# A change to a kernel

A Trainium2 kernel in raw Bass. Each change is traced through the code before it is run; then its result is given, and at the end why.

## The inputs

From the reference program:

~~~python
kernel_name = 'mk_adj_preln_d2_adj_r2_777e24'
~~~

The reference program's inputs, by name, type and shape:

~~~text
x: float32 [128, 128, 512]
adj: float32 [128, 128]
L0_gnn_W_lang: float32 [512, 512]
L0_gnn_W_grav: float32 [512, 512]
L0_gnn_W_V: float32 [512, 512]
L0_gnn_W_O: float32 [512, 512]
L0_gnn_gate_logit: float32 []
L0_gnn_log_sigma: float32 []
L1_gnn_bias: float32 [512]
~~~

## The kernel

This version passes the check below. Parts that the changes do not touch are left out, as marked.

~~~python
from contextlib import ExitStack
import concourse.bass as bass
from concourse import mybir
ALU = mybir.AluOpType
ACT = mybir.ActivationFunctionType
AX = mybir.AxisListType
F32 = mybir.dt.float32
F32R = mybir.dt.float32r
P = 128
GB = 4
SLOTS = 3
BANKS = 4
EPS_LN = 1e-5
EPS = 1e-8
def gnn_pair(nc, x, adj, w_lang, w_grav, w_v, w_o, gate_logit, log_sigma, bias, out):
    B, N, D = x.shape
    assert N == P and B % GB == 0 and D % P == 0 and D <= 512 and D // P == GB
    C = D // P
    NG = B // GB
    TRI = [(a, c) for a in range(C) for c in range(a + 1)]
    SUM, DIFF, SQ, DIFF4, VAR_IN, NEG_MEAN, VAR_BETWEEN, VAR, RSTD, SHIFT = range(10)
    LN_STEPS = 10
    LAST_STEPS = 7
    RN_STEPS = 2
    blk = {ac: n for n, ac in enumerate(TRI)}
    G_USES = 2 * C
    SETUP = C
    PER = G_USES + GB + 2 * GB + GB
    def first_use(i):
        return SETUP + GB + PER * i
    HI_PER = G_USES + 2 * GB
    def first_hi(i):
        return SETUP + GB + HI_PER * i + (C if not isinstance(i, int) or i else 0)
    x_g = x.rearrange("(g b) n d -> g n b d", b=GB)
    out_g = out.rearrange("(g b) n d -> g b n d", b=GB)
    with ExitStack() as ctx:
        def sb(name, shape, dt=F32):
            return ctx.enter_context(nc.sbuf_tensor(name, shape, dt))
        def sem(name):
            return ctx.enter_context(nc.semaphore(name))
        x_ring = sb("x_ring", [P, SLOTS, GB, D])
        h = sb("h", [P, GB, D])
        hT = [sb(f"hT_{s}", [P, C, GB, P], F32R) for s in ("hi", "lo")]
        y = [sb(f"y_{s}", [P, C, GB, 2, P], F32R) for s in ("hi", "lo")]
        Lw = [sb(f"Lw_{s}", [P, 2, len(TRI), P], F32R) for s in ("hi", "lo")]
        MT = [sb(f"MT_{s}", [P, C, D], F32R) for s in ("hi", "lo")]
        v = [sb(f"v_{s}", [P, GB, D], F32R) for s in ("hi", "lo")]
        chain = sb("chain", [P, 3, GB, 2, P])
        P_sb, diag, A = (chain[:, n] for n in range(3))
        K = sb("K", [P, GB, P])
        KT = [sb(f"KT_{s}", [P, GB, P], F32R) for s in ("hi", "lo")]
        x2 = sb("x2", [P, GB, D])
        x_out = sb("x_out", [P, GB, D])
        h2f = sb("h2f", [P, GB, D])
        h2 = [sb(f"h2_{s}", [P, GB, D], F32R) for s in ("hi", "lo")]
# ... lines 56 to 61 left out
        A2 = [sb(f"A2_{s}", [P, P], F32R) for s in ("hi", "lo")]
# ... lines 63 to 73 left out
        sqc = sb("sqc", [P, GB])
        rn = sb("rn", [P, 2, GB])
        rn_lg = rn[:, :, :].rearrange("p l b -> p b l")
        rn_cols = sb("rn_cols", [P, P, GB])
        wr = sb("wr", [P, GB, 2])
        deg = sb("deg", [P, 4, GB, 2])
        raw_l = x2[:, :, :]
        raw_g = h2f[:, :, :]
        raw_v = x_ring[:, SLOTS - 1]
        raw_o = chain[:, 0:2].rearrange("p a b l m -> p (a b l m)").rearrange("p (c n) -> p c n", c=C)
        y_rows = [w[:, :, :, :, :].rearrange("p c b l m -> p (c b l m)").rearrange("p (q n) -> p q n", n=D)
                  for w in y]
        wl_parts = [w[:, 0:C] for w in y_rows]
# ... lines 87 to 89 left out
        rn_dram = nc.dram_tensor("rn_dram", [P, GB], F32).ap()
        ring = ctx.enter_context(nc.psum_tensor("ring", [P, BANKS, 512], F32))
        p_ps = ctx.enter_context(nc.psum_tensor("p_ps", [P, GB, 2, P], F32))
        r_ps = ctx.enter_context(nc.psum_tensor("r_ps", [P, GB, P], F32))
        kt_ps = ctx.enter_context(nc.psum_tensor("kt_ps", [P, GB, P], F32))
        def bank(use):
            return ring[:, use % BANKS]
        side = [p_ps[:, 0:2].rearrange("p b l m -> p (b l m)"), p_ps[:, 2:4].rearrange("p b l m -> p (b l m)"),
# ... lines 98 to 106 left out
        drained = sem("drained")
        hi_ready = sem("hi_ready")
        setup_mm = sem("setup_mm")
        t_done, g_done, p_done, v_done = sem("t_done"), sem("g_done"), sem("p_done"), sem("v_done")
        pt_done, r_done, kt_done, kv_done, l1_done = (
            sem("pt_done"), sem("r_done"), sem("kt_done"), sem("kv_done"), sem("l1_done"))
        h_ready = sem("h_ready")
# ... lines 114 to 123 left out
        deg_step = sem("deg_step")
        k_ready = sem("k_ready")
        kt_split = sem("kt_split")
        h2_split = sem("h2_split")
        ln1_step, ln2_step = sem("ln1_step"), sem("ln2_step")
        h2_split_dve = sem("h2_split_dve")
        ln2_last = sem("ln2_last")
        ln2_rstd = sem("ln2_rstd")
        h2_done = sem("h2_done")
        x2b_ready = sem("x2b_ready")
        diag_ready = sem("diag_ready")
        rn_step = sem("rn_step")
        def passes(hi_lo_lhs, hi_lo_rhs):
            return [(hi_lo_lhs[0], hi_lo_rhs[0]), (hi_lo_lhs[0], hi_lo_rhs[1]), (hi_lo_lhs[1], hi_lo_rhs[0])]
        def wait_for(eng, sem, count):
            if not isinstance(count, int) or count > 0:
                eng.wait_ge(sem, count)
        block = ctx.enter_context(nc.Block())
        @block.sync
        def _(sp):
            def load_x(g):
                sp.dma_start(x_ring[:, bass.ds(g % SLOTS, 1)].rearrange("p s b d -> p (s b) d"),
                             x_g[bass.ds(g, 1)].rearrange("g n b d -> (g n) b d")).then_inc(x_loaded, 16)
            def store_out(g, use):
                for b in range(GB):
                    sp.wait_ge(drained, use + b + 1)
                    sp.dma_start(out_g[bass.ds(g, 1), b].rearrange("g n d -> (g n) d"),
                                 x_out[:, b]).then_inc(out_stored, 16)
            def spread_norms(g):
                sp.wait_ge(rn_step, RN_STEPS * g + 1)
                sp.dma_start(rn_dram, rn[:, 0]).then_inc(rn_stored, 16)
                sp.wait_ge(rn_stored, 16 * g + 16)
                sp.dma_start(rn_cols[:, :, :], rn_dram.unsqueeze(0).to_broadcast([P, P, GB])).then_inc(rn_spread, 16)
            def iteration(i, load=True, store=True, after=True):
                if load:
                    sp.wait_ge(x_loaded, 16 * i + 32)
                    if store:
                        sp.wait_ge(drained, first_use(i) + G_USES + GB)
                    else:
                        sp.wait_ge(w_split, 3 * C)
                    load_x(i + 2)
                if after:
                    spread_norms(i)
                if store:
                    store_out(i - 1, first_use(i) + PER - GB * (1 if after else 2))
            w_rows = w_lang.rearrange("(c p) n -> p c n", p=P)
            for c in range(C):
                sp.dma_start(raw_l[:, c], w_rows[:, c]).then_inc(w_loaded[f"l{c}"], 16)
            sp.dma_start(raw_g, w_grav.rearrange("(c p) n -> p c n", p=P)).then_inc(w_loaded["g"], 16)
            load_x(0)
            sp.dma_start(raw_o, w_o.rearrange("(c p) n -> p c n", p=P)).then_inc(w_loaded["o"], 16)
            sp.dma_start(raw_v, w_v.rearrange("(c p) n -> p c n", p=P)).then_inc(w_loaded["v"], 16)
            sp.wait_ge(x_loaded, 16)
            load_x(1)
            iteration(0, store=False)
            iteration(1)
            with sp.Fori(2, NG - 2) as i:
                iteration(i)
            iteration(NG - 2, load=False)
            iteration(NG - 1, load=False, after=False)
            store_out(NG - 1, first_use(NG))
            sp.wait_ge(out_stored, 16 * GB * NG)
        @block.gpsimd
        def _(pool):
            pool.memset(ident[:, :], 0.0).then_inc(ident_set, 1)
            pool.memset(diag_of[:, :, :], 0.0).then_inc(ident_set, 1)
            pool.memset(off_diag[:, :], 1.0).then_inc(ident_set, 1)
# ... lines 191 to 197 left out
            def std_factors(g, bn, bn_done, t, step):
                pool.wait_ge(bn_done, GB * (g + 1))
                pool.tensor_tensor(t[:, SUM], bn[:, :, 1], bn[:, :, 4], ALU.add).then_inc(step, 1)
                pool.tensor_tensor(t[:, DIFF], bn[:, :, 1], bn[:, :, 4], ALU.subtract).then_inc(step, 1)
                pool.tensor_tensor(t[:, SQ], bn[:, :, 2], bn[:, :, 5], ALU.add).then_inc(step, 1)
                pool.wait_ge(step, LN_STEPS * g + 3)
                pool.tensor_tensor(t[:, DIFF4], t[:, DIFF], quarter[:, :], ALU.mult).then_inc(step, 1)
                pool.tensor_scalar(t[:, VAR_IN], t[:, SQ], 1.0 / D, EPS_LN, ALU.mult, ALU.add).then_inc(step, 1)
                pool.tensor_scalar(t[:, NEG_MEAN], t[:, SUM], -0.5, None, ALU.mult).then_inc(step, 1)
                pool.wait_ge(step, LN_STEPS * g + 4)
                pool.tensor_tensor(t[:, VAR_BETWEEN], t[:, DIFF4], t[:, DIFF], ALU.mult).then_inc(step, 1)
                pool.wait_ge(step, LN_STEPS * g + 7)
                pool.tensor_tensor(t[:, VAR], t[:, VAR_BETWEEN], t[:, VAR_IN], ALU.add).then_inc(step, 1)
                pool.wait_ge(step, LN_STEPS * g + 8)
                pool.tensor_tensor(t[:, RSTD], t[:, VAR], neg_half[:, :], ALU.pow).then_inc(step, 1)
                pool.wait_ge(step, LN_STEPS * g + 9)
                pool.tensor_tensor(t[:, SHIFT], t[:, NEG_MEAN], t[:, RSTD], ALU.mult).then_inc(step, 1)
            def norm1(g):
                wait_for(pool, h_ready, GB * g)
                std_factors(g, bn1, bn1_done, ln1, ln1_step)
            def add_bias(g, b):
                if b == 0:
                    wait_for(pool, out_stored, 16 * GB * g)
                pool.wait_ge(bn2_done, GB * g + b + 1)
                pool.tensor_tensor(x_out[:, b], x2[:, b], bias_sb[:, :], ALU.add).then_inc(x2b_ready, 1)
            def norm2(g):
                std_factors(g, bn2, bn2_done, ln2, ln2_step)
            def h2_lo(g, b):
                pool.wait_ge(h2_hi, GB * g + b + 1)
                pool.tensor_tensor(h2[1][:, b], h2f[:, b], h2[0][:, b].bitcast(F32), ALU.subtract)\
                    .then_inc(h2_split, 1)
            def diagonal(g):
                pool.wait_ge(p_copied, 2 * g + 2)
                wait_for(pool, sq_ready, 2 * g)
                select = diag_of[:, :, :].rearrange("p l m -> p (l m)").unsqueeze(1).to_broadcast([P, GB, 2 * P])
                pool.tensor_tensor(diag.rearrange("p b l m -> p b (l m)"),
                                   P_sb.rearrange("p b l m -> p b (l m)"), select, ALU.mult).then_inc(diag_ready, 1)
            def row_norms(g, steps):
                pool.wait_ge(sq_ready, 2 * g + steps)
                wait_for(pool, k_ready, g)
                pool.tensor_tensor(rn[:, 0], sqc[:, :], neg_half[:, :], ALU.pow).then_inc(rn_step, 1)
                pool.wait_ge(rn_step, RN_STEPS * g + 1)
                pool.tensor_tensor(wr[:, :, :], rn_lg, w8[:, :, :], ALU.mult).then_inc(rn_step, 1)
            def iteration(i, before=True, after=True):
                if after:
                    norm1(i + 1)
                if before:
                    for b in range(GB // 2):
                        add_bias(i - 1, b)
                    norm2(i - 1)
                if after:
                    diagonal(i)
                else:
                    row_norms(i, 3)
                if before:
                    for b in range(GB // 2, GB):
                        add_bias(i - 1, b)
                if after:
                    row_norms(i, 2)
                if before:
                    for b in range(GB):
                        h2_lo(i - 1, b)
# ... lines 260 to 268 left out
            def last_factors(q):
                b0, b1 = q * GB // 2, (q + 1) * GB // 2
                pool.wait_ge(ln2_last, LAST_STEPS * (q + 1))
                pool.tensor_tensor(ln2[:, RSTD, b0:b1], ln2[:, VAR, b0:b1], neg_half[:, b0:b1], ALU.pow)\
                    .then_inc(ln2_rstd, 1)
                pool.wait_ge(ln2_rstd, 2 * q + 1)
                pool.tensor_tensor(ln2[:, SHIFT, b0:b1], ln2[:, NEG_MEAN, b0:b1], ln2[:, RSTD, b0:b1], ALU.mult)\
                    .then_inc(ln2_rstd, 1)
# ... lines 277 to 282 left out
        @block.scalar
        def _(act):
            act.dma_start(gate, gate_logit.unsqueeze(0).to_broadcast([P, 1])).then_inc(consts_loaded, 16)
            act.dma_start(lsig, log_sigma.unsqueeze(0).to_broadcast([P, 1])).then_inc(consts_loaded, 16)
            act.dma_start(adj_sb[:, :], adj).then_inc(consts_loaded, 16)
            act.dma_start(bias_sb[:, :], bias.unsqueeze(0).to_broadcast([P, D])).then_inc(consts_loaded, 16)
            def apply_norm1(g, wait_free=True):
                act.wait_ge(ln1_step, LN_STEPS * (g + 1))
                if wait_free:
                    act.wait_ge(t_done, GB * g)
                for b in range(GB):
                    xb = x_ring[:, bass.ds(g % SLOTS, 1), b].rearrange("p s d -> p (s d)")
                    act.activation(h[:, b], xb, ACT.Relu, bias=ln1[:, SHIFT, b:b + 1],
                                   scale=ln1[:, RSTD, b:b + 1]).then_inc(h_ready, 1)
            def t_hi(g, b, n):
                act.wait_ge(t_done, GB * g + b + 1)
                act.activation(hT[0][:, :, b], bank(n).rearrange("p (c m) -> p c m", c=C), ACT.Copy)\
                   .then_inc(hi_ready, 1)
            def iteration(i, before=True, after=True):
                n = 0
                if before:
                    act.wait_ge(p_done, GB * i)
                for a in range(C):
                    for l in range(2):
                        act.wait_ge(g_done, G_USES * i + n + 1)
                        act.activation(y[0][:, a, :, l], bank(n).rearrange("p (b m) -> p b m", b=GB), ACT.Copy)\
                           .then_inc(hi_ready, 1)
                        n += 1
                        if not before and G_USES - C <= n < G_USES:
                            factor_hi(2 * (n - G_USES + C))
                            factor_hi(2 * (n - G_USES + C) + 1)
                        if before and n == 4:
                            w_g_K_g(i - 1)
                        if before and n == G_USES - 1:
                            kt_copy(i - 1)
                for c in range(C):
                    if not before:
                        act.wait_ge(setup_mm, 3 * C + c + 1)
                        act.activation(MT[0][:, c], bank(n), ACT.Copy).then_inc(hi_ready, 1)
                    n += 1
                if after:
                    apply_norm1(i + 1)
                if before:
                    act.wait_ge(s_ready, i)
                    act.wait_ge(diag_ready, i)
                for half in range(2):
                    act.wait_ge(p_done, GB * i + 2 * half + 2)
                    act.activation(P_sb[:, 2 * half:2 * half + 2], p_ps[:, 2 * half:2 * half + 2], ACT.Copy)\
                       .then_inc(p_copied, 1)
                if not after:
                    shift(i, 2)
                if before:
                    h2_full(i - 1, 0)
                    h2_full(i - 1, 1)
                    act.wait_ge(kv_done, GB * i)
                for b in range(GB):
                    if not after and b == 1:
                        exponentials(i)
                    act.wait_ge(v_done, GB * i + b + 1)
                    act.activation(v[0][:, b], bank(n), ACT.Copy).then_inc(hi_ready, 1)
                    n += 1
                    if after:
                        t_hi(i + 1, b, n)
                        n += 1
                    if not after and b == GB - 2:
                        w_g_K_g(i)
                    if before and b < 3:
                        for q in range(2 * b, 2 * b + 2):
                            (h2_full if b == 0 else h2_copy)(i - 1, q + 2 if b == 0 else q - 2)
                    if b == 0 and after:
                        shift(i, 1)
                if after:
                    exponentials(i)
            def h2_full(g, b, last=False):
                if last:
                    act.wait_ge(ln2_rstd, 2 * (1 + b // (GB // 2)))
                elif b == 0:
                    act.wait_ge(ln2_step, LN_STEPS * (g + 1))
                if b == 0:
                    wait_for(act, h2_split, GB * g)
                act.activation(h2f[:, b], x2[:, b], ACT.Relu, bias=ln2[:, SHIFT, b:b + 1],
                               scale=ln2[:, RSTD, b:b + 1]).then_inc(h2_done, 1)
            def h2_copy(g, b):
                act.wait_ge(h2_done, GB * g + b + 1)
                if b == 0:
                    wait_for(act, l1_done, GB * g)
                act.activation(h2[0][:, b], h2f[:, b], ACT.Copy).then_inc(h2_hi, 1)
            def shift(g, parts):
                act.wait_ge(sq_ready, 2 * g + parts)
                for b in range(GB):
                    e = act.activation(P_sb[:, b, 1], P_sb[:, b, 1], ACT.Identity, bias=sq[:, b, 1:2])
                e.then_inc(p_shifted, 1)
            def exponentials(g):
                act.wait_ge(s_ready, g + 1)
                act.activation(A[:, :, 1], A[:, :, 1], ACT.Exp, scale=inv_sig2).then_inc(exp_done, 1)
            def w_g_K_g(g):
                act.wait_ge(deg_step, 5 * g + 5)
                wait_for(act, kt_done, g)
                for b in range(GB):
                    e = act.activation(K[:, b], A[:, b, 1], ACT.Copy, scale=deg[:, 3, b, 1:2])
                e.then_inc(tg_ready, 1)
            def kt_copy(g):
                act.wait_ge(kt_done, g + 1)
                wait_for(act, kv_done, GB * g)
                act.activation(KT[0][:, :, :], kt_ps[:, :, :], ACT.Copy).then_inc(kt_hi, 1)
            def weight_hi(parts, raw, c, loaded):
                act.wait_ge(loaded, 16)
                act.activation(parts[0][:, c], raw[:, c], ACT.Copy).then_inc(w_hi, 1)
            def factor_hi(q):
                if q < C:
                    weight_hi(wv_parts, raw_v, q, w_loaded["v"])
                else:
                    act.wait_ge(setup_mm, 2 * C + q - C + 1)
                    act.activation(woT_parts[0][:, q - C], side[q - C], ACT.Copy).then_inc(side_hi, 1)
            def lw_hi(l, banks, done):
                for c in range(C):
                    act.wait_ge(setup_mm, C * l + c + 1)
                    for a in range(c, C):
                        e = act.activation(Lw[0][:, l, blk[a, c]], banks[c][:, (a - c) * P:(a - c + 1) * P],
                                           ACT.Copy, scale=0.5 if a == c else 1.0)
                    e.then_inc(done, 1)
            for c in range(C):
                weight_hi(wl_parts, raw_l, c, w_loaded[f"l{c}"])
            for c in range(C):
                weight_hi(wg_parts, raw_g, c, w_loaded["g"])
            lw_hi(0, [bank(c) for c in range(C)], hi_ready)
            act.wait_ge(consts_loaded, 16 * 4)
            act.activation(egate, gate, ACT.Exp, scale=-1.0).then_inc(exp_gate, 1)
            act.activation(sig, lsig, ACT.Exp).then_inc(exp_gate, 1)
            apply_norm1(0, wait_free=False)
            lw_hi(1, side, side_hi)
            for b in range(GB):
                t_hi(0, b, SETUP + b)
            act.wait_ge(a2_step, 1)
            act.activation(A2[0][:, :], adj2[:, :], ACT.Copy).then_inc(a2_hi, 1)
            iteration(0, before=False)
            iteration(1)
            with act.Fori(2, NG - 1) as i:
                iteration(i)
# ... lines 422 to 427 left out
        def _(dve):
            def part(t):
                return t.bitcast(F32)
            def lo(out, ps, hi, n_hi):
                dve.wait_ge(hi_ready, n_hi)
                return dve.tensor_tensor(out, ps, part(hi), ALU.subtract)
            def t_lo(b, n, n_hi):
                return lo(hT[1][:, :, b], bank(n).rearrange("p (c m) -> p c m", c=C), hT[0][:, :, b], n_hi)
            def x_stats(g, b0, b1):
                if b0 == 0:
                    dve.wait_ge(x_loaded, 16 * g + 16)
                    wait_for(dve, ln1_step, LN_STEPS * g)
                for b in range(b0, b1):
                    xb = x_ring[:, bass.ds(g % SLOTS, 1), b].rearrange("p s d -> p (s d)")
                    dve.bn_stats(bn1[:, b], xb).then_inc(bn1_done, 1)
            def similarities(g, last=False):
                if last:
                    dve.wait_ge(r_done, 1)
                else:
                    dve.wait_ge(rn_spread, 16 * g + 16)
                dve.wait_ge(s_ready, g + 1)
                by_col = r_ps[:, :, :] if last else rn_cols[:, :, :].rearrange("p m b -> p b m")
                dve.tensor_tensor(A[:, :, 0], A[:, :, 0], by_col, ALU.mult).then_inc(a_ready, 1)
            maskb = mask[:, :].unsqueeze(1).to_broadcast([P, GB, P])
            def mask_l(g):
                dve.wait_ge(a_ready, 3 * g + 1)
                dve.scalar_tensor_tensor(out=A[:, :, 0], in0=A[:, :, 0], scalar=0.0, in1=maskb,
                                         op0=ALU.max, op1=ALU.mult).then_inc(a_ready, 1)
            def mask_g(g):
                dve.wait_ge(exp_done, g + 1)
                dve.scalar_tensor_tensor(out=A[:, :, 1], in0=A[:, :, 1], scalar=1.0, in1=maskb,
                                         op0=ALU.min, op1=ALU.mult).then_inc(a_ready, 1)
            def row_factors(g):
                dve.wait_ge(a_ready, 3 * g + 3)
                dve.tensor_reduce(deg[:, 0], A, AX.X, ALU.add).then_inc(deg_step, 1)
                dve.wait_ge(deg_step, 5 * g + 1)
                dve.tensor_tensor(deg[:, 1], deg[:, 0], rn_lg, ALU.mult).then_inc(deg_step, 1)
                dve.wait_ge(deg_step, 5 * g + 2)
                dve.tensor_scalar(deg[:, 1], deg[:, 1], EPS, None, ALU.max).then_inc(deg_step, 1)
                dve.wait_ge(deg_step, 5 * g + 3)
                dve.reciprocal(deg[:, 2], deg[:, 1]).then_inc(deg_step, 1)
                dve.wait_ge(deg_step, 5 * g + 4)
                dve.wait_ge(rn_step, RN_STEPS * (g + 1))
                dve.tensor_tensor(deg[:, 3], deg[:, 2], wr[:, :, :], ALU.mult).then_inc(deg_step, 1)
            def combine(g):
                dve.wait_ge(tg_ready, g + 1)
                for b in range(GB):
                    e = dve.scalar_tensor_tensor(out=K[:, b], in0=A[:, b, 0], scalar=deg[:, 3, b, 0:1],
                                                 in1=K[:, b], op0=ALU.mult, op1=ALU.add)
                e.then_inc(k_ready, 1)
            def kt_lo(g):
                dve.wait_ge(kt_hi, g + 1)
                dve.tensor_tensor(KT[1][:, :, :], kt_ps[:, :, :], part(KT[0][:, :, :]), ALU.subtract).then_inc(kt_split, 1)
            def residual(g, n, use, last=False):
                wait_for(dve, h2_done, GB * g)
                wait_for(dve, x2b_ready, GB * g)
                def add(b):
                    xb = x_ring[:, bass.ds(g % SLOTS, 1), b].rearrange("p s d -> p (s d)")
                    dve.wait_ge(kv_done, GB * g + b + 1)
                    dve.tensor_tensor(x2[:, b], bank(n + b), xb, ALU.add).then_inc(drained, 1)
                def stats(b):
                    dve.wait_ge(drained, use + b + 1)
                    dve.bn_stats(bn2[:, b], x2[:, b]).then_inc(bn2_done, 1)
                if last:
                    for b in range(GB):
                        add(b)
                        stats(b)
                        if b % 2 == 1:
                            last_factors(b - 1, b + 1, b // 2 * LAST_STEPS)
                    return
                add(0)
                for b in range(1, GB):
                    add(b)
                    stats(b - 1)
                stats(GB - 1)
            def last_factors(b0, b1, before):
                t = [ln2[:, n, b0:b1] for n in range(LN_STEPS)]
                m0, m1, q0, q1 = (bn2[:, b0:b1, n] for n in (1, 4, 2, 5))
                dve.wait_ge(ln2_step, LN_STEPS * (NG - 1))
                dve.wait_ge(h2_done, GB * (NG - 1))
                dve.wait_ge(bn2_done, GB * (NG - 1) + b1)
                dve.tensor_tensor(t[SUM], m0, m1, ALU.add).then_inc(ln2_last, 1)
                dve.tensor_tensor(t[DIFF], m0, m1, ALU.subtract).then_inc(ln2_last, 1)
                dve.tensor_tensor(t[SQ], q0, q1, ALU.add).then_inc(ln2_last, 1)
                dve.wait_ge(ln2_last, before + 2)
# ... lines 513 to 520 left out
            def h2_lo(g, b):
                dve.wait_ge(h2_hi, GB * g + b + 1)
                dve.tensor_tensor(h2[1][:, b], h2f[:, b], part(h2[0][:, b]), ALU.subtract).then_inc(h2_split_dve, 1)
            def output(g, b, n):
                dve.wait_ge(l1_done, GB * g + b + 1)
                dve.wait_ge(x2b_ready, GB * g + b + 1)
                dve.tensor_tensor(x_out[:, b], bank(n), x_out[:, b], ALU.add).then_inc(drained, 1)
            def iteration(i, before=True, after=True):
                n = 0
                hi = first_hi(i)
                for a in range(C):
                    for l in range(2):
                        hi = hi + 1
                        lo(y[1][:, a, :, l], bank(n).rearrange("p (b m) -> p b m", b=GB), y[0][:, a, :, l], hi)\
                            .then_inc(drained, 1)
                        n += 1
                        if not before and G_USES - C <= n < G_USES:
                            factor_lo(2 * (n - G_USES + C))
                            factor_lo(2 * (n - G_USES + C) + 1)
                        if before and n == 1:
                            mask_g(i - 1)
                        if before and n == 2:
                            row_factors(i - 1)
                        if before and n == 4:
                            combine(i - 1)
                        if n == G_USES - 2:
                            if before and after:
                                x_stats(i + 1, 0, GB // 2)
                            if before:
                                kt_lo(i - 1)
                            if before and after:
                                x_stats(i + 1, GB // 2, GB)
                        if not before and n == G_USES:
                            x_stats(i + 1, 0, GB)
                if before:
                    residual(i - 1, n, first_use(i) + n)
                else:
                    for c in range(C):
                        hi += 1
                        lo(MT[1][:, c], bank(n + c), MT[0][:, c], hi).then_inc(drained, 1)
                n += GB
                if not after:
                    last_chain(i, n, hi)
                    return
                for b in range(GB):
                    hi = hi + 1
                    lo(v[1][:, b], bank(n), v[0][:, b], hi).then_inc(drained, 1)
                    n += 1
                    hi = hi + 1
                    t_lo(b, n, hi).then_inc(drained, 1 if before or b < GB - 1 else 1 + GB)
                    n += 1
                    if b == 0:
                        dve.wait_ge(diag_ready, i + 1)
                        wait_for(dve, rn_step, RN_STEPS * i)
                        wait_for(dve, p_shifted, i)
                        dve.tensor_reduce(sq[:, :, :], diag, AX.X, ALU.add).then_inc(sq_ready, 1)
                        dve.wait_ge(sq_ready, 2 * i + 1)
                        dve.tensor_scalar(sqc[:, :], sq[:, :, 0], EPS * EPS, None, ALU.max).then_inc(sq_ready, 1)
                    if b == 2:
                        sum_s(i)
                if before:
                    for b in range(GB - 1):
                        output(i - 1, b, n + b)
                similarities(i)
                if before:
                    output(i - 1, GB - 1, n + GB - 1)
                mask_l(i)
            def sum_s(g):
                dve.wait_ge(pt_done, g + 1)
                dve.tensor_tensor(A, p_ps[:, :, :, :], P_sb, ALU.add).then_inc(s_ready, 1)
            def last_chain(i, n, hi):
                select = diag_of[:, :, :].rearrange("p l m -> p (l m)").unsqueeze(1).to_broadcast([P, GB // 2, 2 * P])
                dve.wait_ge(rn_step, RN_STEPS * i)
# ... lines 594 to 604 left out
                def v_lo(b):
                    lo(v[1][:, b], bank(n + b), v[0][:, b], hi + b + 1).then_inc(drained, 1)
                v_lo(0)
                sum_s(i)
# ... lines 609 to 620 left out
            def weight_lo(parts, raw, c, n):
                dve.wait_ge(w_hi, n)
                dve.tensor_tensor(parts[1][:, c], raw[:, c], part(parts[0][:, c]), ALU.subtract).then_inc(w_split, 1)
            def factor_lo(q):
                if q < C:
                    weight_lo(wv_parts, raw_v, q, 2 * C + q + 1)
                else:
                    dve.wait_ge(side_hi, q + 1)
                    dve.tensor_tensor(woT_parts[1][:, q - C], side[q - C], part(woT_parts[0][:, q - C]),
                                      ALU.subtract).then_inc(side_split, 1)
            def lw_lo(l, banks, hi_done, done):
                for c in range(C):
                    dve.wait_ge(hi_done, c + 1)
                    for a in range(c, C):
                        e = dve.scalar_tensor_tensor(
                            out=Lw[1][:, l, blk[a, c]], in0=banks[c][:, (a - c) * P:(a - c + 1) * P],
                            scalar=0.5 if a == c else 1.0, in1=part(Lw[0][:, l, blk[a, c]]),
                            op0=ALU.mult, op1=ALU.subtract)
                    e.then_inc(done, 1)
# ... lines 640 to 659 left out
                dve.tensor_copy(w8[:, b], scal[:, 2:4]).then_inc(scalars, 1)
            lw_lo(1, side, side_hi, side_split)
            for b in range(GB):
                t_lo(b, SETUP + b, SETUP + b + 1).then_inc(drained, 1)
            dve.wait_ge(a2_hi, 1)
            dve.tensor_tensor(A2[1][:, :], adj2[:, :], part(A2[0][:, :]), ALU.subtract).then_inc(a2_step, 1)
            iteration(0, before=False)
            iteration(1)
            with dve.Fori(2, NG - 1) as i:
                iteration(i)
            iteration(NG - 1, after=False)
            g = NG - 1
            residual(g, 0, first_use(g) + PER - GB, last=True)
            h2_lo(g, 0)
            for b in range(1, GB):
                h2_lo(g, b)
                output(g, b - 1, b - 1)
            output(g, GB - 1, GB - 1)
        @block.tensor
        def _(pe):
            def free(use):
                wait_for(pe, drained, use - BANKS + 1)
            def transposes_h(g, b, n, use):
                pe.wait_ge(h_ready, GB * g + b + 1)
                free(use)
                for c in range(C):
                    mm = pe.transpose(bank(n)[:, c * P:(c + 1) * P], h[:, b, c * P:(c + 1) * P], ident[:, :])
                mm.then_inc(t_done, 1)
            def product(out, terms):
                for k, (lhsT, rhs) in enumerate(terms):
                    mm = pe.matmul(out, lhsT, rhs, start=(k == 0), stop=(k == len(terms) - 1))
                return mm
            def y_block(a, l, n, use):
                free(use)
                product(bank(n), [t for c in range(a + 1) for t in passes(
                    [w[:, l, blk[a, c]] for w in Lw],
                    [w[:, c].rearrange("p b m -> p (b m)") for w in hT])]).then_inc(g_done, 1)
            def transposes_K(g):
                pe.wait_ge(k_ready, g + 1)
                for b in range(GB):
                    mm = pe.transpose(kt_ps[:, b], K[:, b], ident[:, :])
                mm.then_inc(kt_done, 1)
            def k_v(g, b, n, use):
                free(use)
                product(bank(n), passes([w[:, b] for w in KT], [w[:, b] for w in v])).then_inc(kv_done, 1)
            def layer1(g, b, n, use, last=False):
                if last:
                    pe.wait_ge(h2_split_dve, b + 1)
                else:
                    pe.wait_ge(h2_split, GB * g + b + 1)
                free(use)
                product(bank(n), passes([w[:, :] for w in A2], [w[:, b] for w in h2])).then_inc(l1_done, 1)
            def transposes_rn(g):
                pe.wait_ge(rn_step, RN_STEPS * (g + 1))
                for b in range(GB):
                    mm = pe.transpose(r_ps[:, b], rn[:, 0, b:b + 1].to_broadcast([P, P]), ident[:, :])
                mm.then_inc(r_done, 1)
            def iteration(i, before=True, after=True):
                n, use = 0, first_use(i)
                for a in range(C):
                    for l in range(2):
                        y_block(a, l, n, use + n)
                        n += 1
                        if before and n == G_USES - 1:
                            transposes_K(i - 1)
                        if not before and n == 1:
                            pe.wait_ge(side_split, C)
                if before:
                    pe.wait_ge(kt_split, i)
                    for b in range(GB):
                        k_v(i - 1, b, n + b, use + n + b)
                else:
                    pe.wait_ge(w_split, 3 * C)
                    pe.wait_ge(side_split, 2 * C)
                    for c in range(C):
                        free(use + n + c)
                        product(bank(n + c), [t for e in range(C) for t in passes(
                            [w[:, e, c * P:(c + 1) * P] for w in wv_parts], [w[:, e] for w in woT_parts])])\
                            .then_inc(setup_mm, 1)
                n += GB
                pe.wait_ge(drained, use + G_USES)
                for b in range(GB):
                    product(p_ps[:, b].rearrange("p l m -> p (l m)"), [t for a in range(C) for t in passes(
                        [w[:, a, b] for w in hT],
                        [w[:, a, b].rearrange("p l m -> p (l m)") for w in y])]).then_inc(p_done, 1)
                if not before:
                    pe.wait_ge(drained, use + G_USES + C)
                for b in range(GB):
                    free(use + n)
                    product(bank(n), [t for c in range(C) for t in passes(
                        [w[:, c, b] for w in hT], [w[:, c] for w in MT])]).then_inc(v_done, 1)
                    n += 1
                    if b == (2 if after else 0):
                        pe.wait_ge(p_shifted, i + 1)
                        for k in range(2 * GB):
                            mm = pe.transpose(p_ps[:, k // 2, k % 2], P_sb[:, k // 2, k % 2], ident[:, :])
                        mm.then_inc(pt_done, 1)
                        if not after:
                            transposes_rn(i)
                    if after:
                        transposes_h(i + 1, b, n, use + n)
                        n += 1
                if before:
                    for b in range(GB):
                        if not after and b == GB // 2:
                            transposes_K(i)
                        layer1(i - 1, b, n + b, use + n + b)
            rows = [bank(c) for c in range(C)], side
            for l, parts in enumerate((wl_parts, wg_parts)):
                for e in range(C):
                    pe.wait_ge(w_split, C * l + e + 1)
                    for c in range(C):
                        for k, (lhsT, rhs) in enumerate(passes([w[:, e, c * P:(c + 1) * P] for w in parts],
                                                               [w[:, e, c * P:D] for w in parts])):
                            mm = pe.matmul(rows[l][c][:, 0:D - c * P], lhsT, rhs,
                                           start=(e == 0 and k == 0), stop=(e == C - 1 and k == 2))
                        if e == C - 1:
                            mm.then_inc(setup_mm, 1)
            pe.wait_ge(ident_ready, 4)
            for b in range(GB):
                transposes_h(0, b, SETUP + b, SETUP + b)
            pe.wait_ge(w_loaded["o"], 16)
            for c in range(C):
                pe.wait_ge(side_split, c + 1)
                for q in range(C):
                    mm = pe.transpose(side[c][:, q * P:(q + 1) * P], raw_o[:, q, c * P:(c + 1) * P], ident[:, :])
                mm.then_inc(setup_mm, 1)
            pe.wait_ge(drained, SETUP + GB)
            iteration(0, before=False)
            pe.wait_ge(a2_step, 2)
            iteration(1)
            with pe.Fori(2, NG - 1) as i:
                iteration(i)
            iteration(NG - 1, after=False)
            g = NG - 1
            use = first_use(g) + PER - GB
            pe.wait_ge(kt_split, NG)
            for b in range(GB):
                k_v(g, b, b, use + b)
            for b in range(GB):
                layer1(g, b, b, use + GB + b, last=True)
_INS = ["x", "adj", "L0_gnn_W_lang", "L0_gnn_W_grav", "L0_gnn_W_V", "L0_gnn_W_O",
        "L0_gnn_gate_logit", "L0_gnn_log_sigma", "L1_gnn_bias"]
def kernel(**inputs):
# ... lines 804 to 808 left out
    for name in _INS:
# ... lines 810 to 813 left out
        args.append(nc.dram_tensor(f"in_{name}", a.shape, mybir.dt.from_np(a.dtype), kind="ExternalInput").ap())
    out = nc.dram_tensor("out", arrays["in_x"].shape, F32, kind="ExternalOutput").ap()
# ... lines 816 to 819 left out
~~~

## The check

Each version is built for the chip and then run in the instruction-level simulator with its race detector on. The run must end, and the outputs must be finite and agree with the reference within bounds. A version can fail by a data race, a semaphore race, a deadlock, NaN or inf, wrong values, a read of memory that it has not written, or a refusal by the build. The simulator fills memory that was never written with NaN and refuses most reads of bytes that still belong to an earlier tile.

## Change 1, to the kernel above

~~~diff
--- before.py
+++ after.py
@@ -7,6 +7,7 @@
 F32 = mybir.dt.float32
 F32R = mybir.dt.float32r
 P = 128
+Q = 32
 GB = 4
 SLOTS = 3
 BANKS = 4
@@ -23,12 +24,15 @@
     LAST_STEPS = 7
     RN_STEPS = 2
     blk = {ac: n for n, ac in enumerate(TRI)}
+    NQ = P // Q
+    TURN = 16 * NQ * NQ
+    assert C == NQ
     G_USES = 2 * C
     SETUP = C
-    PER = G_USES + GB + 2 * GB + GB
+    PER = G_USES + GB + GB + GB
     def first_use(i):
         return SETUP + GB + PER * i
-    HI_PER = G_USES + 2 * GB
+    HI_PER = G_USES + GB
     def first_hi(i):
         return SETUP + GB + HI_PER * i + (C if not isinstance(i, int) or i else 0)
     x_g = x.rearrange("(g b) n d -> g n b d", b=GB)
@@ -77,6 +81,8 @@
         rn_cols = sb("rn_cols", [P, P, GB])
         wr = sb("wr", [P, GB, 2])
         deg = sb("deg", [P, 4, GB, 2])
+        h_turned = sb("h_turned", [P, NQ, C * GB * Q])
+        h_blocks = h2f[:, :, :].rearrange("p b d -> p (b d)").rearrange("p (j e) -> p j e", j=NQ)
         raw_l = x2[:, :, :]
         raw_g = h2f[:, :, :]
         raw_v = x_ring[:, SLOTS - 1]
@@ -127,6 +133,8 @@
         h2_split = sem("h2_split")
         ln1_step, ln2_step = sem("ln1_step"), sem("ln2_step")
         h2_split_dve = sem("h2_split_dve")
+        blocks_ready, turned = sem("blocks_ready"), sem("turned")
+        ht_hi, ht_lo = sem("ht_hi"), sem("ht_lo")
         ln2_last = sem("ln2_last")
         ln2_rstd = sem("ln2_rstd")
         h2_done = sem("h2_done")
@@ -138,6 +146,10 @@
         def wait_for(eng, sem, count):
             if not isinstance(count, int) or count > 0:
                 eng.wait_ge(sem, count)
+        def h_columns(b):
+            return h_turned[:, :, :].rearrange("p i (c b q) -> p c b i q", c=C, b=GB)[:, :, b]
+        def hT_columns(part, b):
+            return hT[part][:, :, b].rearrange("p c (i q) -> p c i q", q=Q)
         block = ctx.enter_context(nc.Block())
         @block.sync
         def _(sp):
@@ -154,7 +166,15 @@
                 sp.dma_start(rn_dram, rn[:, 0]).then_inc(rn_stored, 16)
                 sp.wait_ge(rn_stored, 16 * g + 16)
                 sp.dma_start(rn_cols[:, :, :], rn_dram.unsqueeze(0).to_broadcast([P, P, GB])).then_inc(rn_spread, 16)
+            def turn_h(g):
+                sp.wait_ge(blocks_ready, GB * g)
+                for i in range(NQ):
+                    for j in range(NQ):
+                        sp.dma_start(h_turned[j * Q:(j + 1) * Q, i], h_blocks[i * Q:(i + 1) * Q, j])\
+                          .then_inc(turned, 16)
             def iteration(i, load=True, store=True, after=True):
+                if after:
+                    turn_h(i + 1)
                 if load:
                     sp.wait_ge(x_loaded, 16 * i + 32)
                     if store:
@@ -165,7 +185,7 @@
                 if after:
                     spread_norms(i)
                 if store:
-                    store_out(i - 1, first_use(i) + PER - GB * (1 if after else 2))
+                    store_out(i - 1, first_use(i) + PER - GB)
             w_rows = w_lang.rearrange("(c p) n -> p c n", p=P)
             for c in range(C):
                 sp.dma_start(raw_l[:, c], w_rows[:, c]).then_inc(w_loaded[f"l{c}"], 16)
@@ -181,7 +201,7 @@
                 iteration(i)
             iteration(NG - 2, load=False)
             iteration(NG - 1, load=False, after=False)
-            store_out(NG - 1, first_use(NG))
+            store_out(NG - 1, first_use(NG) + GB)
             sp.wait_ge(out_stored, 16 * GB * NG)
         @block.gpsimd
         def _(pool):
@@ -286,18 +306,26 @@
             act.dma_start(lsig, log_sigma.unsqueeze(0).to_broadcast([P, 1])).then_inc(consts_loaded, 16)
             act.dma_start(adj_sb[:, :], adj).then_inc(consts_loaded, 16)
             act.dma_start(bias_sb[:, :], bias.unsqueeze(0).to_broadcast([P, D])).then_inc(consts_loaded, 16)
-            def apply_norm1(g, wait_free=True):
-                act.wait_ge(ln1_step, LN_STEPS * (g + 1))
-                if wait_free:
-                    act.wait_ge(t_done, GB * g)
-                for b in range(GB):
+            def normalize(g, b0):
+                if b0 == 0:
+                    act.wait_ge(ln1_step, LN_STEPS * (g + 1))
+                    if isinstance(g, int) and g == 1:
+                        act.wait_ge(t_done, GB)
+                    elif not isinstance(g, int) or g > 1:
+                        act.wait_ge(blocks_ready, GB * (g - 1))
+                for b in range(b0, b0 + GB // 2):
                     xb = x_ring[:, bass.ds(g % SLOTS, 1), b].rearrange("p s d -> p (s d)")
                     act.activation(h[:, b], xb, ACT.Relu, bias=ln1[:, SHIFT, b:b + 1],
                                    scale=ln1[:, RSTD, b:b + 1]).then_inc(h_ready, 1)
-            def t_hi(g, b, n):
-                act.wait_ge(t_done, GB * g + b + 1)
+            def t_hi(b, n):
+                act.wait_ge(t_done, b + 1)
                 act.activation(hT[0][:, :, b], bank(n).rearrange("p (c m) -> p c m", c=C), ACT.Copy)\
                    .then_inc(hi_ready, 1)
+            def turned_hi(g, b):
+                if b == 0:
+                    act.wait_ge(turned, TURN * g)
+                act.wait_ge(v_done, GB * (g - 1) + b + 1)
+                act.activation(hT_columns(0, b), h_columns(b), ACT.Copy).then_inc(ht_hi, 1)
             def iteration(i, before=True, after=True):
                 n = 0
                 if before:
@@ -315,13 +343,13 @@
                             w_g_K_g(i - 1)
                         if before and n == G_USES - 1:
                             kt_copy(i - 1)
+                        if after and G_USES - 2 <= n < G_USES:
+                            normalize(i + 1, (n - G_USES + 2) * GB // 2)
                 for c in range(C):
                     if not before:
                         act.wait_ge(setup_mm, 3 * C + c + 1)
                         act.activation(MT[0][:, c], bank(n), ACT.Copy).then_inc(hi_ready, 1)
                     n += 1
-                if after:
-                    apply_norm1(i + 1)
                 if before:
                     act.wait_ge(s_ready, i)
                     act.wait_ge(diag_ready, i)
@@ -342,8 +370,7 @@
                     act.activation(v[0][:, b], bank(n), ACT.Copy).then_inc(hi_ready, 1)
                     n += 1
                     if after:
-                        t_hi(i + 1, b, n)
-                        n += 1
+                        turned_hi(i + 1, b)
                     if not after and b == GB - 2:
                         w_g_K_g(i)
                     if before and b < 3:
@@ -360,6 +387,7 @@
                     act.wait_ge(ln2_step, LN_STEPS * (g + 1))
                 if b == 0:
                     wait_for(act, h2_split, GB * g)
+                    act.wait_ge(turned, TURN * (min(g + 2, NG - 1) if isinstance(g, int) else g + 2))
                 act.activation(h2f[:, b], x2[:, b], ACT.Relu, bias=ln2[:, SHIFT, b:b + 1],
                                scale=ln2[:, RSTD, b:b + 1]).then_inc(h2_done, 1)
             def h2_copy(g, b):
@@ -409,10 +437,11 @@
             act.wait_ge(consts_loaded, 16 * 4)
             act.activation(egate, gate, ACT.Exp, scale=-1.0).then_inc(exp_gate, 1)
             act.activation(sig, lsig, ACT.Exp).then_inc(exp_gate, 1)
-            apply_norm1(0, wait_free=False)
+            normalize(0, 0)
+            normalize(0, GB // 2)
             lw_hi(1, side, side_hi)
             for b in range(GB):
-                t_hi(0, b, SETUP + b)
+                t_hi(b, SETUP + b)
             act.wait_ge(a2_step, 1)
             act.activation(A2[0][:, :], adj2[:, :], ACT.Copy).then_inc(a2_hi, 1)
             iteration(0, before=False)
@@ -440,6 +469,16 @@
                 for b in range(b0, b1):
                     xb = x_ring[:, bass.ds(g % SLOTS, 1), b].rearrange("p s d -> p (s d)")
                     dve.bn_stats(bn1[:, b], xb).then_inc(bn1_done, 1)
+            def turn_blocks(g, b):
+                if b == 0 and not (isinstance(g, int) and g < 3):
+                    dve.wait_ge(h2_split, GB * (g - 2))
+                dve.wait_ge(h_ready, GB * g + b + 1)
+                out = h_blocks.rearrange("p j (c b q) -> p c b j q", c=C, b=GB)[:, :, b]
+                dve.transpose(out, h[:, b].rearrange("p (c j q) -> p c j q", c=C, j=NQ)).then_inc(blocks_ready, 1)
+            def turned_lo(g, b):
+                dve.wait_ge(ht_hi, GB * (g - 1) + b + 1)
+                dve.tensor_tensor(hT_columns(1, b), h_columns(b), part(hT_columns(0, b)), ALU.subtract)\
+                   .then_inc(ht_lo, 1)
             def similarities(g, last=False):
                 if last:
                     dve.wait_ge(r_done, 1)
@@ -525,7 +564,7 @@
                 dve.wait_ge(l1_done, GB * g + b + 1)
                 dve.wait_ge(x2b_ready, GB * g + b + 1)
                 dve.tensor_tensor(x_out[:, b], bank(n), x_out[:, b], ALU.add).then_inc(drained, 1)
-            def iteration(i, before=True, after=True):
+            def iteration(i, before=True, after=True, stats=True):
                 n = 0
                 hi = first_hi(i)
                 for a in range(C):
@@ -543,15 +582,12 @@
                             row_factors(i - 1)
                         if before and n == 4:
                             combine(i - 1)
-                        if n == G_USES - 2:
-                            if before and after:
-                                x_stats(i + 1, 0, GB // 2)
-                            if before:
-                                kt_lo(i - 1)
-                            if before and after:
-                                x_stats(i + 1, GB // 2, GB)
-                        if not before and n == G_USES:
-                            x_stats(i + 1, 0, GB)
+                        if after and n >= G_USES - 1:
+                            turn_blocks(i + 1, 2 * (n - G_USES + 1))
+                        if before and n == G_USES - 1:
+                            kt_lo(i - 1)
+                        if after and n >= G_USES - 1:
+                            turn_blocks(i + 1, 2 * (n - G_USES + 1) + 1)
                 if before:
                     residual(i - 1, n, first_use(i) + n)
                 else:
@@ -564,11 +600,10 @@
                     return
                 for b in range(GB):
                     hi = hi + 1
-                    lo(v[1][:, b], bank(n), v[0][:, b], hi).then_inc(drained, 1)
+                    lo(v[1][:, b], bank(n), v[0][:, b], hi)\
+                        .then_inc(drained, 1 if before or b < GB - 1 else 1 + GB)
                     n += 1
-                    hi = hi + 1
-                    t_lo(b, n, hi).then_inc(drained, 1 if before or b < GB - 1 else 1 + GB)
-                    n += 1
+                    turned_lo(i + 1, b)
                     if b == 0:
                         dve.wait_ge(diag_ready, i + 1)
                         wait_for(dve, rn_step, RN_STEPS * i)
@@ -578,6 +613,8 @@
                         dve.tensor_scalar(sqc[:, :], sq[:, :, 0], EPS * EPS, None, ALU.max).then_inc(sq_ready, 1)
                     if b == 2:
                         sum_s(i)
+                    if stats and b >= 2:
+                        x_stats(i + 2, (b - 2) * GB // 2, (b - 1) * GB // 2)
                 if before:
                     for b in range(GB - 1):
                         output(i - 1, b, n + b)
@@ -663,13 +700,15 @@
                 t_lo(b, SETUP + b, SETUP + b + 1).then_inc(drained, 1)
             dve.wait_ge(a2_hi, 1)
             dve.tensor_tensor(A2[1][:, :], adj2[:, :], part(A2[0][:, :]), ALU.subtract).then_inc(a2_step, 1)
+            x_stats(1, 0, GB)
             iteration(0, before=False)
             iteration(1)
-            with dve.Fori(2, NG - 1) as i:
+            with dve.Fori(2, NG - 2) as i:
                 iteration(i)
+            iteration(NG - 2, stats=False)
             iteration(NG - 1, after=False)
             g = NG - 1
-            residual(g, 0, first_use(g) + PER - GB, last=True)
+            residual(g, 0, first_use(NG), last=True)
             h2_lo(g, 0)
             for b in range(1, GB):
                 h2_lo(g, b)
@@ -679,8 +718,8 @@
         def _(pe):
             def free(use):
                 wait_for(pe, drained, use - BANKS + 1)
-            def transposes_h(g, b, n, use):
-                pe.wait_ge(h_ready, GB * g + b + 1)
+            def transposes_h(b, n, use):
+                pe.wait_ge(h_ready, b + 1)
                 free(use)
                 for c in range(C):
                     mm = pe.transpose(bank(n)[:, c * P:(c + 1) * P], h[:, b, c * P:(c + 1) * P], ident[:, :])
@@ -716,6 +755,7 @@
                 mm.then_inc(r_done, 1)
             def iteration(i, before=True, after=True):
                 n, use = 0, first_use(i)
+                wait_for(pe, ht_lo, GB * i)
                 for a in range(C):
                     for l in range(2):
                         y_block(a, l, n, use + n)
@@ -756,9 +796,6 @@
                         mm.then_inc(pt_done, 1)
                         if not after:
                             transposes_rn(i)
-                    if after:
-                        transposes_h(i + 1, b, n, use + n)
-                        n += 1
                 if before:
                     for b in range(GB):
                         if not after and b == GB // 2:
@@ -777,7 +814,7 @@
                             mm.then_inc(setup_mm, 1)
             pe.wait_ge(ident_ready, 4)
             for b in range(GB):
-                transposes_h(0, b, SETUP + b, SETUP + b)
+                transposes_h(b, SETUP + b, SETUP + b)
             pe.wait_ge(w_loaded["o"], 16)
             for c in range(C):
                 pe.wait_ge(side_split, c + 1)
@@ -792,7 +829,7 @@
                 iteration(i)
             iteration(NG - 1, after=False)
             g = NG - 1
-            use = first_use(g) + PER - GB
+            use = first_use(NG)
             pe.wait_ge(kt_split, NG)
             for b in range(GB):
                 k_v(g, b, b, use + b)
~~~

### Trace

1. The hunks, in order.
 - Constants: `Q=32`, `NQ=4`, `TURN=256`, `PER` 24→20, `HI_PER` 16→12.
 - Buffers: new `h_turned` [128,4,512] fp32; `h_blocks` is a view of `h2f`.
 - Semaphores `blocks_ready`, `turned`, `ht_hi`, `ht_lo`; views `h_columns`, `hT_columns`.
 - SP: `turn_h` (16 DMAs), called first in an iteration; `store_out` bases.
 - ACT: `normalize` replaces `apply_norm1`, moved to n=6,7; `turned_hi` replaces the later `t_hi`; `h2_full` gains a `turned` wait.
 - DVE: `turn_blocks`, `turned_lo`, `x_stats` moved one group earlier, `kt_lo` at n=7, Fori split, tail `use`.
 - PE: `ht_lo` wait at the top, per-iteration `transposes_h` removed, tail `use`.

2. Does the two-stage transpose give hT? The Trainium skill's VectorE page says the DVE transposes independent 32×32 blocks. With input viewed `p c j q`, output partition 32i+q, index (j,c,b,r) holds h[node 32i+r, feature 128c+32j+q]. The DMA puts h_blocks[32i+q, j] at h_turned[32j+q, i]. `h_columns` reads (c,i,r) at partition 32j+q, which is feature 128c+32j+q, node 32i+r. `hT_columns` splits the node axis as (i q). The layouts agree. Each DMA moves 32 rows of 512 floats, and the 16 pairs (i,j) cover all of `h_turned`, so no byte is read unwritten.

3. Are the new operands legal? The transpose is SBUF to SBUF, fp32, with three free dims. `turned_lo` has three free dims on `h_columns`; the skill's scalar-operand page describes the two-tensor layout as three 3-D patterns. Both inputs start at partition 0. The subtraction operands are fp32 (`part` bitcasts). Nothing printed forbids fp32 in the transpose; the skill's figure there is for bf16 only, so a small doubt remains.

4. Does the space hold? `h_turned` adds 8192 B per partition. Visible large tensors, in bytes: x_ring 24576, h 8192, hT 16384, y 32768, Lw 20480, MT 16384, v 16384, chain 12288, K 2048, KT 4096, x2 8192, x_out 8192, h2f 8192, h2 16384, A2 1024, rn_cols 2048; sum 197632, plus sqc, rn, wr and deg at 16+32+32+128=208, giving 197840. With the new buffer 206032. The usable space is about 208 KiB, leaving about 6,800. Left-out declarations (ident, diag_of, off_diag, bias, adjacency, mask, small statistics) cannot be totalled; bias is 2048 and six 128-wide fp32 matrices' worth with diag_of doubled about 3584. It appears to fit narrowly, and no printed line shows an overflow.

5. Do the counters match? `drained` per middle iteration: y 8, residual 4, v 4, output 4 = 20 = `PER`. Iteration 0: y 8, MT 4, v 1+1+1+5 = 20. `first_use(0)=8`, `first_use(1)=28`, all multiples of 4, so bank(n) and use stay aligned. `hi_ready`: setup 8; iteration 0 adds 8+4+4=16, so 24 = `first_hi(1)` = 8+12+4. Later iterations add 12. PE's layer1 uses are 16..19, so `first_use(i)+PER-GB` = +16 matches the stores. In the tail, k_v occupies `first_use(NG)`..+3 and outputs start at +4, matching `store_out(NG - 1, first_use(NG) + GB)`. last_chain's middle is left out; its arguments n=12 and hi keep their meaning.

6. Can `turn_blocks` overwrite live `h2f`? For iteration i, g=i+1 and the wait is `h2_split >= GB*(g-2)`. At i=2: g=3, 4, so h2 of group 0 is split. Pool's `h2_lo` itself waited `h2_hi`, so ACT's copy has read too. For i=0 the previous tenant is raw_g, read by ACT then by DVE's own `weight_lo`, which waits `w_hi`. For i=1 the previous tenant is the turn of group 1; its DMAs finished before `turned_hi(1,0)` (turned 256), and `turned_lo(1)` waited `ht_hi`. Closed for first, middle and last (g=NG-1 waits GB*(NG-3)).

7. Can `h2_full` overwrite blocks still being read by DMA? In ACT iteration i, `h2_full(i-1,0)` waits TURN*(i+1), exactly the DMAs of group i+1. At i=NG-1 the `min` gives TURN*(NG-1), the final total. Ordered.

8. Could increments of two turns mix on `turned`? `turn_h(i+2)` waits `blocks_ready` 4(i+2), which follows `turned_lo(i+1)` on DVE, which waits `ht_hi`, after ACT saw the full 256(i+1). The skill's DMA page says only the full 16 per DMA means all data landed; the wait is on the full sum, so intermediate values are never used.

9. Is `h_turned` reused safely? The next writes follow `blocks_ready` for i+2, which needs `h_ready` for i+2, after ACT's y copies, after `g_done`, after PE's `wait_for(pe, ht_lo, GB * i)` at the next trip. All reads by ACT and DVE are behind that chain.

10. hT: `turned_hi(i+1,b)` waits `v_done` 4i+b+1. PE matmuls complete in order, so the earlier y and p products, and v's own reads of hT[:, :, b], are done. `turned_lo` follows `ht_hi`. PE iteration i+1 waits `ht_lo` 4(i+1) before y_block. Closed.

11. h itself: `normalize(g)` waits `t_done` 4 for g=1, else `blocks_ready` 4(g-1), after the DVE read of the old h. `turn_blocks` waits `h_ready` 4g+b+1.

12. Does moving `x_stats` starve or corrupt? `x_stats(i+2)` waits x_loaded 16(i+2)+16; SP issues that load after `turn_h(i+1)` and drained `first_use(i)+12`, reached at residual, before DVE's v loop. At i=0 it waits w_split 12, produced by n=4..5 of DVE. The `ln1_step` wait 10(i+2) means norm1(i+1) has read bn1. Group 1 is covered by `x_stats(1, 0, GB)`, groups 2..NG-1 by trips 0..NG-3; `stats=False` drops NG. The ring slots are i, i+1, i+2 once residual(i-1) has drained.

13. Is there a cycle through the new waits? DVE at n=7 needs ACT's normalize at n=6, then kt_hi from ACT n=7 before normalize b=2,3; DVE n=8 needs those. normalize needs only pool's `norm1(i+1)`, the first pool work of iteration i. Pool's prior `h2_lo(i-2)` comes from ACT's previous iteration. SP's turn follows DVE n=8; ACT waits on it only after all y copies. SP's previous store and norm spread end with DVE iteration i-1. sum_s waits pt_done, then p_shifted, then sq_ready at b=0, which precedes it. No cycle.

14. Weighing: every new buffer has a writer before its first read, and counts and waits close on first, middle and last trips. The riskiest access is the `h_blocks` alias over `h2f`, closed by `dve.wait_ge(h2_split, GB * (g - 2))` and the `turned` wait in `h2_full`. Remaining doubt is space in left-out lines and the fp32 transpose's operand rules. The forecast is a pass.

Verdict before the run: it passes the check (chance of passing: 77 in 100).

### Result

The version passed the check. It also gave the right result on a Trainium2 chip.

## Why change 1 passed

A near version failed with a data race:

~~~text
PsumBankConflict: PSUM bank conflict (core 0): PE WRITE(ring) and the earlier DVE READ(ring) both use PSUM bank 1, partitions 0-31, and nothing orders them: the earlier instruction is DVE instruction #1701 and engine PE is only synchronized with DVE instructions through #1700.
Prior Instruction I-1791 : DVE TensorTensor wait:S[x2b_ready]>=122 out=[dt.float32@x_out_set+512:[[2048, 128], [1, 512]]] in=[dt.float32@ring_set+512:[[2048, 128], [1, 512]], dt.float32@x_out_set+512:[[2048, 128], [1, 512]]] op=AluOpType.add  update:S[drained]++1
[cut]
~~~

From that version to this one:

~~~diff
--- before.py
+++ after.py
@@ -169,5 +169,4 @@
             def turn_h(g):
                 sp.wait_ge(blocks_ready, GB * g)
-                wait_for(sp, ht_lo, GB * (g - 1))
                 for i in range(NQ):
                     for j in range(NQ):
@@ -203,5 +202,5 @@
             iteration(NG - 2, load=False)
             iteration(NG - 1, load=False, after=False)
-            store_out(NG - 1, first_use(NG))
+            store_out(NG - 1, first_use(NG) + GB)
             sp.wait_ge(out_stored, 16 * GB * NG)
         @block.gpsimd
@@ -710,5 +709,5 @@
             iteration(NG - 1, after=False)
             g = NG - 1
-            residual(g, 0, first_use(g) + PER - GB, last=True)
+            residual(g, 0, first_use(NG), last=True)
             h2_lo(g, 0)
             for b in range(1, GB):
@@ -831,5 +830,5 @@
             iteration(NG - 1, after=False)
             g = NG - 1
-            use = first_use(g) + PER - GB
+            use = first_use(NG)
             pe.wait_ge(kt_split, NG)
             for b in range(GB):
~~~

The easiest place to break was the tail's base use. With the `h` transposes gone from the other trips, the last trip, which never had them, makes 8 y, 4 k_v, 4 v and 4 layer1 uses: all 20 of `PER`. The tail must therefore start at `use = first_use(NG)`. The passing kernel had PER 24 and a last trip without the four transpose uses, so `first_use(g) + PER - GB` was right there.

The near version kept that expression on PE. The message's `x2b_ready` wait of 122 gives g=30, b=1, hence NG=32. `first_use(31)` is 628 and `first_use(32)` is 648. The stale base is 644, so `free` at b=1 waits for `drained` 642. The printed pattern needs 646, the count that `output(30, 1)` completes when it has read bank 1.

The message names that DVE read, #1701, and a PE write to bank 1, likely of `k_v(31, 1)`. PE was synchronized only through #1700, likely by `kt_split`, whose last producer is left out.

The rule, from the message and the Trainium skill's PSUM page: PE must not write a bank and quadrant while DVE reads it, and something must order the two. The corrected base makes the ring wait count that read.

The trace in hindsight. The forecast was right. Step 5 decided it: k_v at `first_use(NG)`, outputs four later; recounted, 648 after the last trip, 652 after the residual, 653 at the first output. It counted iteration 0 and a middle trip, but leaned on left-out `last_chain` for the last.

Step 13 is false where it says "normalize needs only pool's `norm1(i+1)`": it also waits `blocks_ready` 4i, or `t_done` 4 for group 1, as step 11 says. That count comes from DVE's previous trip, so no cycle follows.

The pass settles the doubts of steps 3 and 4, the fp32 transpose and space, for this build. Step 9's chain through `ht_lo` holds.

To carry over. When a change removes per-iteration uses of a PSUM ring, recount the peeled last trip and the tail separately: an offset that made up for uses the last trip skipped goes stale, and a ring wait then falls short by that amount.
